# A change to a kernel

A Trainium2 kernel in raw Bass. Each change is traced through the code before it is run; then its result is given, and at the end why.

## The inputs

From the reference program:

~~~python
kernel_name = 'mk_seq_postln_d1_jaxref_r8_03d467'
~~~

The reference program's inputs, by name, type and shape:

~~~text
L0_attn_x: float32 [1, 2048, 128]
L0_attn_W_in: float32 [784, 128]
L0_attn_dt_W: float32 [16, 16]
L0_attn_dt_b: float32 [16]
L0_attn_A_log: float32 [16]
L0_attn_D_param: float32 [16]
L0_attn_W_out: float32 [128, 128]
L0_attn_norm_w: float32 [128]
L0_ffn_keys: float32 [16, 128]
L0_ffn_w1: float32 [16, 512, 128]
L0_ffn_b1: float32 [16, 512]
L0_ffn_w2: float32 [16, 128, 512]
L0_ffn_b2: float32 [16, 128]
L0_ffn_rw: float32 [16, 128]
L0_ffn_rb: float32 [16]
~~~

## The kernel

This version passes the check below. Parts that the changes do not touch are left out, as marked.

~~~python
from contextlib import ExitStack
import numpy as np
import concourse.bass as bass
from concourse import mybir
ALU = mybir.AluOpType
ACT = mybir.ActivationFunctionType
AX_X = mybir.AxisListType.X
F32 = mybir.dt.float32
BF16 = mybir.dt.bfloat16
I32 = mybir.dt.int32
U32 = mybir.dt.uint32
P = 128
D = 128
S = 2048
# ... lines 15 to 17 left out
NC = P // Q
# ... lines 19 to 24 left out
E, TOPK, F = 16, 4, 512
# ... lines 26 to 28 left out
NF, NM = S * TOPK // P, E // 2
NBLK = NF + NM
EARLY = 5
NE = (EARLY * 2 * P * TOPK - E * (P - 1)) // P + 1
# ... lines 33 to 35 left out
WB = F + FB + D
GT = 2
NG = NT // GT
ROW = D + 3 * TOPK
RA, RI, RG = D, D + TOPK, D + 2 * TOPK
SKIP = float(4 * S * TOPK)
# ... lines 42 to 89 left out
def const_table():
# ... lines 91 to 93 left out
    cols["before"] = (p < np.arange(P)[None]) * 1.0
    cols["eids"] = np.tile(np.arange(E), (P, TOPK)) * 1.0
    cols["ebase"] = np.tile(np.arange(E) * S, (P, 1)) * 1.0
    cols["tokid"] = (np.arange(NT)[None] * P + p)[:, :, None] * TOPK + np.arange(TOPK)[None, None] * 1.0
    cols["tokid"] = cols["tokid"].reshape(P, NT * TOPK)
# ... lines 99 to 118 left out
def small_table(dt_b, a_log, d_param, rb, norm_w):
    p = np.arange(P)[:, None]
    def rep(v):
        return np.broadcast_to(v[None, :], (P, v.shape[0]))
    same = (p // Q) == (np.arange(P)[None] // Q)
# ... lines 124 to 129 left out
def block_and_moe(nc, d, debug=None):
    at, _ = const_table()
    with ExitStack() as ctx:
# ... lines 133 to 177 left out
        before = sb("before", [P, P], BF16)
        ones16 = sb("ones16", [P, P], BF16)
        def ring(n, name, shape, dt=F32):
# ... lines 181 to 198 left out
        gd, ge = two("gd", [P, NC, TOPK]), two("ge", [P, NC, TOPK])
        gsum, gr = two("gsum", [P, NC]), two("gr", [P, NC])
        oh, ohs = two("oh", [P, NC, TOPK, E], BF16), two("ohs", [P, NC, TOPK, E])
        base = [sb(f"base{i}", [P, E]) for i in range(2)]
        pos = two("pos", [P, NC, E])
        sli = sb("sli", [P, NT, TOPK], I32)
# ... lines 205 to 226 left out
        sel8 = two("sel8", [P, 2, TOPK])
# ... lines 228 to 238 left out
        y4 = [group_view(w1f, 0, g, TOPK * D) for g in range(NG)]
# ... lines 240 to 245 left out
        late = bank[1]
# ... lines 247 to 257 left out
        def out_rows(q):
            return late[:, q * DE:q * DE + D]
        xrows = nc.dram_tensor("xrows", (E * S, ROW), F32, kind="Internal").ap()
        yrows = nc.dram_tensor("yrows", (S * TOPK, D), F32, kind="Internal").ap()
# ... lines 262 to 286 left out
        sent, sent2 = sems("sent", TOPK), sems("sent_late", TOPK)
# ... lines 288 to 304 left out
        def pair(stage, m_, first=0):
# ... lines 306 to 315 left out
        def _(sp):
# ... lines 317 to 327 left out
            sp.dma_start(xrows.rearrange("(e r) w -> r e w", e=E)[0:P, :, :],
                         zrow[:].unsqueeze(1).broadcast_to([P, E, ROW])).then_inc(zero_out, 16)
# ... lines 330 to 335 left out
            for k in range(TOPK):
                sp.wait_ge(sent[k], 16 * 2 * EARLY)
            def rows_in(s):
# ... lines 339 to 341 left out
                if b.peeled and b.off == NE:
                    sp.wait_ge(tab_done, 2)
                    for k in range(TOPK):
# ... lines 345 to 359 left out
            for g in range(NG):
                sp.dma_start(y4[g], yrows.rearrange("(g t p k) d -> g p t (k d)", g=NG, t=GT, k=TOPK)[g]
# ... lines 362 to 369 left out
        def _(pe):
            mm = pe.matmul
# ... lines 372 to 374 left out
            def dt_products(g):
# ... lines 376 to 378 left out
                for t in range(lo, hi):
                    if t % 4 == 0:
                        pe.wait_ge(ld[f"xT{t // 4}"], 16)
                    m = mm(bank[DT_BANKS[g]][:, t * H:(t + 1) * H], xT_all[:, t * P:(t + 1) * P], wdt[:, :], start=True, stop=True)
                m.then_inc(dtp_mm, 1)
            def decays(g):
# ... lines 385 to 393 left out
                mm(decay_sums(g)[:, 0:w], sm("decay"), dAg, start=True, stop=True)
                for k in range(2):
                    mm(chunk_totals(g, k), chunk[:, k, :], dAg, start=True, stop=True)
                for s in range(2):
                    for q in range(NC):
                        m = mm(decay_sums(g)[s * Q:(s + 1) * Q, w + q * w // 2:w + (q + 1) * w // 2].rearrange(
                            "p (m h) -> p m h", h=H), sm("decay")[:, q * Q:(q + 1) * Q], by_pair[:, :, s, :],
                            start=True, stop=True, skip_group_check=True)
                m.then_inc(dec_mm, 1)
            def key_sums(_):
                pe.wait_ge(kw_dve, 1)
                mm(bank[5][:, 16:16 + E], ones[:, :], kw[:, :], start=True, stop=True).then_inc(ksq_mm, 1)
            def z_products(g):
# ... lines 407 to 409 left out
                for k in range(g * ZG, min(g * ZG + ZG, NT)):
                    pe.wait_ge(xTp_pool, k // 4 + 1)
                    m = mm(bank[Z_BANKS[g]][:, (k - g * ZG) * D:(k - g * ZG + 1) * D], xTp[:, k, :], winT[:, 640:768],
                           start=True, stop=True)
                m.then_inc(z_mm, 1)
            def key_squares(_):
# ... lines 416 to 419 left out
                mm(bank[5][:, 16:16 + E], ones[:, :], ksq[:, :], start=True, stop=True)
                pe.wait_ge(kw_dve, 2)
                mm(bank[5][:, 32:32 + E], wonat[:, :], idkw[:, D:DE], start=True, stop=True).then_inc(ksq_mm, 1)
            def project(t):
                after(s1["b_act"], t)
                pe.wait_ge(s1["cb_act"], t + 1)
                mm(bank[0][:, 0:D], xT_all[:, t * P:(t + 1) * P], winT[:, 0:D], start=True, stop=True)
# ... lines 427 to 431 left out
            def project_cb(t):
# ... lines 433 to 436 left out
                for k, c0 in enumerate((384, 512, 128, 256)):
                    m = mm(bank[2][:, k * P:(k + 1) * P], winT[:, c0:c0 + P], xT_all[:, t * P:(t + 1) * P],
                           start=True, stop=True)
                m.then_inc(s1["cbt_mm"], 1)
            def scores(t):
# ... lines 442 to 447 left out
                for j in range(2):
                    for q in range(NC):
                        for r, b in enumerate(score_banks):
                            rows = slice(r * HR * NS, (r + 1) * HR * NS)
                            m = mm(bank[b][q * Q:(q + 1) * Q, j * P:(j + 1) * P], c_[rows, 2 + j, q * Q:(q + 1) * Q],
                                   cbd[t % 2][rows, j, q, :], start=True, stop=True, skip_group_check=True)
                m.then_inc(s1["sc_mm"], 1)
            def states(t):
                if t == 0:
                    pe.wait_ge(ts_dve, 1)
                pe.wait_ge(s1["b_act"], t + 1)
                after(s1["sm1_dve"], t)
                after(s1["ds_dve"], t // 2)
                for g in range(2 * H // 4):
                    j, r = divmod(g, 4)
                    to = states_at[r * HR * NS:(r + 1) * HR * NS, j * Q:(j + 1) * Q].rearrange("p (a s x) -> p a s x", a=2, s=2)
                    m = mm(to[:, :, t % 2, :], bs[t % 2][:, g * 32:(g + 1) * 32],
                           xz[t % 4][:, g * 32:(g + 1) * 32].rearrange("p (a x) -> p a x", a=2), start=True, stop=True, skip_group_check=True)
                m.then_inc(s1["st_mm"], 1)
            def y_cross(m_):
                if m_ == 0:
                    pe.wait_ge(fE_act, 1)
                    pe.wait_ge(fC_act, 1)
                pe.wait_ge(s1["e_act"], m_ + 1)
                pe.wait_ge(s1["cb_act"], 2 * m_ + 2)
                pe.wait_ge(s1["yit_act"], 2 * m_ + 2)
                for j in range(2):
                    for q in range(NC):
                        for s in range(2):
                            m = mm(bank[5][s * Q:(s + 1) * Q, q * D + j * 64:q * D + (j + 1) * 64],
                                   cb[(2 * m_ + s) % 4][:, j, q * Q:(q + 1) * Q], hs[m_ % 2][:, s * NC + q, j, :],
                                   start=(j == 0 and q == 0), stop=False, skip_group_check=True)
                m.then_inc(s1["yc_mm"], 1)
            def y_intra(t):
                pe.wait_ge(s1["xz_dve"], t + 1)
                if t % 2:
                    pe.wait_ge(s1["yit_act"], t)
                else:
                    after(s1["y_dve"], t // 2)
                if t == 0:
                    pe.wait_ge(kb_done, 1)
                    pe.wait_ge(wo_done0, 2)
                for a in (0, 2, 1, 3):
                    if a < 2:
                        pe.wait_ge(s1[f"sm{a}_dve"], t + 1)
                    for c_ in range(4):
                        h = 4 * a + c_
                        m = mm(turned_y[32 * c_:32 * c_ + NC * HD, a * Q:(a + 1) * Q], xz[t % 4][:, h * NC * HD:(h + 1) * NC * HD],
                               sc[t % 4][:, a % 2 * 8 + a // 2 * 2 + c_ // 2 * 4 + c_ % 2, :], start=True, stop=True, skip_group_check=True)
                m.then_inc(s1["yi_mm"], 1)
            def y_back(m_):
                pick = ident.rearrange("p (c z q w) -> p q c z w", c=4, z=2, q=NC)[:, :, :, 0, :]
                pe.wait_ge(s1["yit_act"], 2 * m_ + 2)
                for a in range(4):
                    for s in range(2):
                        y = bank[5][s * Q:(s + 1) * Q, 0:NC * D].rearrange("p (q a c w) -> p q a c w", q=NC, a=4, c=4)
                        m = mm(y[:, :, a, :, :], yiT[s][:, a * Q:(a + 1) * Q], pick, start=False, stop=(a == 3),
                               skip_group_check=True)
                m.then_inc(s1["y_mm"], 1)
            def skip_products(m_):
                if m_ == 0:
                    pe.wait_ge(wxd_done, 1)
                    pe.wait_ge(wo_done0, 2)
                for q in range(NC):
                    mm(bank[5][:, 256 + q * D:256 + (q + 1) * D], xTp[:, 2 * m_ + q, :], wxd[:, :], start=False, stop=True,
                       skip_group_check=True)
            def y_transpose(m_):
                if m_ == 0:
                    pe.wait_ge(fC_act, 3)
                    pe.wait_ge(ts_dve, 3)
                pe.wait_ge(s1["yg_dve"], m_ + 1)
                after(s1["base_dve"], m_)
                for q in range(NC):
                    m = pe.transpose(late[:, q * D:(q + 1) * D], yg[m_ % 2][:, q, :], ident)
                m.then_inc(s1["yt_mm"], 1)
            def out_product(m_):
                if m_ == 0:
                    pe.wait_ge(wo_done0, 2)
                    pe.wait_ge(ld["idn"], 16)
                pe.wait_ge(s1["yt_act"], m_ + 1)
                for q in range(NC):
                    mm(late[:, q * DE:(q + 1) * DE], xTp[:, 2 * m_ + q, :], idkw[:, :], start=True, stop=False)
                    m = mm(late[:, q * DE:(q + 1) * DE], yT[m_ % 2][:, q, :], woutn[:, :], start=False, stop=True)
                m.then_inc(s1["wo_mm"], 1)
            def positions(m_):
                if m_ == 0:
                    pe.wait_ge(bf_done, 1)
                pe.wait_ge(s1["oh_dve"], m_ + 1)
                if m_ < NP - 2:
# ... lines 537 to 552 stand in the diff
            mm(bank[5][:, 0:H], dtlow[:, 0:D], dtlow[:, D:D + H], start=True, stop=True).then_inc(wc_mm, 1)
            pe.wait_ge(wc_cp, 1)
            pe.wait_ge(ld["small"], 16)
            pe.wait_ge(ones_dve, 1)
            key_sums(0)
            dt_products(0)
            for g in range(NZ - 2):
                z_products(g)
            decays(0)
            for g in range(NZ - 2, NZ):
                z_products(g)
            project_cb(0)
            dt_products(1)
            project(0)
            project_cb(1)
            states(0)
            scores(0)
            decays(1)
            project(1)
            project_cb(2)
            decays(2)
            key_squares(0)
            states(1)
            def early_blocks():
                pe.wait_ge(c1, 13)
                mm(early_tab.rearrange("p (k b) -> p k b", k=2), ones[:, :], dg[:, 0:2, 0:NE], start=True, stop=True
                   ).then_inc(tb0_mm, 1)
            def blocks():
                pe.wait_ge(c2, LINKS_DG)
                mm(bank[5][:, 64:64 + 4 * NBP], ones[:, :], dg[:].rearrange("p k b -> p (k b)"),
                   start=True, stop=True).then_inc(tb_mm, 1)
            for s in range(1, NP):
                tile(scores, 2 * s - 2, first=2)
                pair(y_cross, s - 2, first=0)
                pair(skip_products, s - 2, first=0)
                pair(y_back, s - 2, first=0)
                tile(project_cb, 2 * s, first=4)
                tile(states, 2 * s - 1, first=3)
                tile(y_intra, 2 * s - 2)
                pair(positions, s - 3)
                tile(scores, 2 * s - 1)
                tile(project, 2 * s, first=2)
                pair(y_transpose, s - 2)
                tile(project_cb, 2 * s + 1, first=3)
                pair(out_product, s - 2)
                tile(project, 2 * s + 1, first=3)
                tile(states, 2 * s, first=2)
                tile(y_intra, 2 * s - 1)
            def rows_transpose(b):
                pe.wait_ge(got[b.slot(RB)], b.rows_got(RB))
                if b.had(1):
                    pe.wait_ge(s3["bt_act"], b.back(1).count())
                pe.transpose(turned_rows(), xb[b.slot(RB)][:, 0:D], ident).then_inc(s3["bt_mm"], 1)
            def hidden(b):
                u, w = b.slot(2), w1c[b.slot(RB)]
                pe.wait_ge(s3["bt_act"], b.count())
                pe.wait_ge(s3["w1_dve"], b.count())
                if b.had(2):
                    pe.wait_ge(s3["ht_act"], b.back(2).count())
                if b.mixed():
                    for f in range(FB):
                        for h, wh in enumerate((w, w1d[b.slot(RB)])):
                            m = mm(hidden_bank(u)[:, f * P + h * HB:f * P + (h + 1) * HB], wh[:, f * P:(f + 1) * P],
                                   xbT[u][:, h * HB:(h + 1) * HB], start=True, stop=True, skip_group_check=True)
                    m.then_inc(s3["h_mm"], 1)
                    return
                for f in range(FB):
                    m = mm(hidden_bank(u)[:, f * P:(f + 1) * P], w[:, f * P:(f + 1) * P], xbT[u][:, :], start=True, stop=True)
                m.then_inc(s3["h_mm"], 1)
            def expert_out(b):
                u = b.slot(2)
                if b.mixed():
                    ex = expert_at(mybir.EngineType.PE, b.entry(0))
                    pe.wait_ge(s3["w2_act"], b.off - NF + 1)
                    pe.wait_ge(s3["ht_act"], b.count())
                    pe.wait_ge(s3["yb_dve"], b.back(2).count())
                    for f in range(FB):
                        for h in range(2):
                            m = mm(out_bank(u)[h * HB:(h + 1) * HB, :], hT[u][:, f * P + h * HB:f * P + (h + 1) * HB],
                                   w2d[u][:, f, :] if h else w2s[:, bass.ds(ex, 1), f, :], start=(f == 0), stop=(f == FB - 1),
                                   skip_group_check=True)
# ... lines 634 to 639 left out
                for f in range(FB):
                    m = mm(out_bank(u), hT[u][:, f * P:(f + 1) * P], w2s[:, bass.ds(ex, 1), f, :],
# ... lines 642 to 691 left out
            for g in range(NG):
                mm(bank[g][:, 0:GT * D].rearrange("p (t d) -> p t d", t=GT), ident,
                   rows_all[:, g * GT:(g + 1) * GT, 0:D], start=True, stop=False)
                if g < NG - 1:
                    mm(bank[NG - 1][:, 0:GT * D].rearrange("p (t d) -> p t d", t=GT), ident,
                       rows_all[:, g * GT:(g + 1) * GT, 0:D], start=True, stop=True)
            for g in range(NG):
                pe.wait_ge(y4in[g], 16)
                for k in (2, 3):
                    mm(bank[g][:, 0:GT * D].rearrange("p (t d) -> p t d", t=GT), ident,
                       y4[g][:, :, k * D:(k + 1) * D], start=False, stop=False)
                pe.wait_ge(sf["c_fin"], g + 1)
                mm(bank[g][:, 0:GT * D].rearrange("p (t d) -> p t d", t=GT), ident, s4[g],
                   start=False, stop=True).then_inc(sf["sum_fin"], 1)
        @block.vector
        def _(ve):
# ... lines 708 to 713 left out
            def skip_weights(_):
                ve.wait_ge(ld["win"], 16)
                tt(wxd[:].rearrange("p (h w) -> p h w", h=H), winT[:, 0:D].rearrange("p (h w) -> p h w", h=H),
                   sm("D_param").unsqueeze(2).broadcast_to([P, H, HD]), ALU.mult).then_inc(wxd_done, 1)
# ... lines 718 to 735 left out
            def row_constants(_):
                ve.wait_ge(ld["cst"], 16)
                ve.tensor_copy(before[:], c("before"))
                ve.tensor_copy(ones16[:], ones[:]).then_inc(bf_done, 1)
                ve.tensor_copy(rows_all[:, :, RI:RG], c("tokid").rearrange("p (t k) -> p t k", t=NT))
            def dt_inputs(g):
# ... lines 742 to 744 left out
                tt(dtu[:, lo:hi, :], bank[DT_BANKS[g]][:, lo * H:hi * H].rearrange("p (t h) -> p t h", t=n),
                   sm("dt_b").unsqueeze(1).broadcast_to([P, n, H]), ALU.add).then_inc(dtu_dve, 1)
# ... lines 747 to 749 left out
            def dt_steps(g):
# ... lines 751 to 757 left out
                stt(out=dA[:, lo:hi, :], in0=dts[:, lo:hi, :], scalar=-1.0,
                    in1=expA[:].unsqueeze(1).broadcast_to([P, n, H]), op0=ALU.mult, op1=ALU.mult).then_inc(dA_dve, 1)
# ... lines 760 to 779 left out
            def take_x(t):
# ... lines 781 to 783 left out
                tt(xz[t % 4][:].rearrange("p (h q w) -> p q h w", h=H, q=NC),
                   by_head(bank[0][:, 0:D]).unsqueeze(1).broadcast_to([P, NC, H, HD]),
                   fBz[:, t, :, :].unsqueeze(3).broadcast_to([P, NC, H, HD]), ALU.mult).then_inc(s1["xz_dve"], 1)
# ... lines 787 to 797 left out
            def causal(t, r):
# ... lines 799 to 801 left out
                tt(sc[t % 4][:, r * HH:(r + 1) * HH, :].rearrange("p (b h) i -> p b h i", b=2),
                   two_banks.rearrange("p b (h i) -> p b h i", h=H // 4),
                   sm("causal").unsqueeze(1).unsqueeze(1).broadcast_to([P, 2, H // 4, Q]), ALU.mult).then_inc(s1[f"sm{r}_dve"], 1)
# ... lines 805 to 808 left out
            def y_scale(m_):
# ... lines 810 to 812 left out
                tt(yr[m_ % 2][:].rearrange("p q (h w) -> p q h w", h=H),
                   bank[5][:, 0:NC * D].rearrange("p (q h w) -> p q h w", q=NC, h=H),
                   fC[:, :, m_, :].unsqueeze(3).broadcast_to([P, NC, H, HD]), ALU.mult).then_inc(s1["ys_dve"], 1)
# ... lines 816 to 860 left out
            def key_bias(m_):
                ve.wait_ge(s1["xq_dve"], m_ + 1)
                tt(kbx[m_ % 2][:], kb[:].unsqueeze(1).broadcast_to([P, NC, E]),
                   xq[m_ % 2][:].unsqueeze(2).broadcast_to([P, NC, E]), ALU.add).then_inc(s1["kl_dve"], 1)
            def logits(m_):
                root_of_var(m_)
                ve.wait_ge(s1["kl_dve"], m_ + 1)
                for q in range(NC):
                    m = stt(out=lg[m_ % 2][:, q, :], in0=late[:, q * DE + D:(q + 1) * DE], scalar=rv[m_ % 2][:, q:q + 1],
# ... lines 870 to 881 left out
            def below_best(m_):
                ve.wait_ge(s1["mx_dve"], m_ + 1)
                after(s1["ge_act"], m_ - 1)
                tt(gd[m_ % 2][:], v8[m_ % 2][:, :, 0:TOPK], v8[m_ % 2][:, :, 0:1].broadcast_to([P, NC, TOPK]),
                   ALU.subtract).then_inc(s1["gd_dve"], 1)
            def one_hot(m_):
                ve.wait_ge(s1["ix_dve"], m_ + 1)
                after(s1["pos_mm"], m_ - 1)
                tt(oh[m_ % 2][:], c("eids").rearrange("p (k e) -> p k e", k=TOPK).unsqueeze(1).broadcast_to([P, NC, TOPK, E]),
                   i8[m_ % 2][:, :, 0:TOPK].unsqueeze(3).broadcast_to([P, NC, TOPK, E]), ALU.is_equal).then_inc(s1["oh_dve"], 1)
            def pack_ids(m_):
                ve.wait_ge(s1["ix_dve"], m_ + 1)
                ve.tensor_copy(rows_all[:, 2 * m_:2 * m_ + 2, RA:RI], i8[m_ % 2][:, :, 0:TOPK]).then_inc(s1["pk_dve"], 1)
            def next_base(m_):
                now = c("ebase") if m_ == 0 else base[m_ % 2][:]
                tt(base[(m_ + 1) % 2][:], late[:, 320:320 + E], now, ALU.add).then_inc(s1["base_dve"], 1)
            def place(m_):
# ... lines 899 to 901 left out
                tt(pos[m_ % 2][:], late[:, 288:288 + NC * E].rearrange("p (q e) -> p q e", q=NC),
                   now.unsqueeze(1).broadcast_to([P, NC, E]), ALU.add).then_inc(s1["pl_dve"], 1)
                next_base(m_)
            def slots(m_):
                ve.wait_ge(s1["pl_dve"], m_ + 1)
                tt(ohs[m_ % 2][:], oh[m_ % 2][:], pos[m_ % 2][:].unsqueeze(2).broadcast_to([P, NC, TOPK, E]),
# ... lines 908 to 911 left out
            def gates(m_):
# ... lines 913 to 920 left out
                tt(rows_all[:, 2 * m_:2 * m_ + 2, RG:ROW], ge[m_ % 2][:], gr[m_ % 2][:].unsqueeze(2).broadcast_to([P, NC, TOPK]),
# ... lines 922 to 1098 left out
            def picks():
# ... lines 1100 to 1102 left out
                mark(tt(cnn[:], eeq[:].unsqueeze(1).broadcast_to([P, 2, E]), own[:], ALU.mult))
# ... lines 1104 to 1149 left out
            def ids(b):
# ... lines 1151 to 1156 left out
                stt(out=sel8[u][:], in0=x[:, RA:RI].unsqueeze(1).broadcast_to([P, 2, TOPK]), scalar=eid,
# ... lines 1158 to 1315 left out
        def _(ac):
# ... lines 1317 to 1390 left out
            def yT_copy(m_):
                ac.wait_ge(s1["yt_mm"], m_ + 1)
                after(s1["wo_mm"], m_ - 1)
                act(yT[m_ % 2][:].rearrange("p q d -> p (q d)"), late[:, 0:NC * D], cp).then_inc(s1["yt_act"], 1)
# ... lines 1395 to 1411 left out
            def ids_packed(m_):
                ac.wait_ge(s1["ix_dve"], m_ + 1)
                act(rows_all[:, 2 * m_:2 * m_ + 2, RA:RI], i8[m_ % 2][:, :, 0:TOPK], cp).then_inc(s1["pk_act"], 1)
# ... lines 1415 to 1568 left out
        def _(po):
# ... lines 1570 to 1580 left out
            def send_one(m_, i):
                g, k = 2 * m_ + i // TOPK, i % TOPK
# ... lines 1583 to 1600 left out
            def send(m_):
                ready(m_)
                for i in range(2 * TOPK):
# ... lines 1604 to 1616 left out
            def chunk_factors(g):
# ... lines 1618 to 1621 left out
                po.tensor_tensor(of_chunks, of_chunks, sm("head16").unsqueeze(1).broadcast_to([P, k1 - k0, H]),
# ... lines 1623 to 1632 left out
                for mm_ in range(m0, m1):
                    m = po.tensor_copy(gmx[:, mm_, :].rearrange("p (a w c) -> p a w c", a=4, w=HD),
                                       gm[:, mm_, :, :].rearrange("p c a -> p a c").unsqueeze(2).broadcast_to([P, 4, HD, CP + 1]))
# ... lines 1636 to 1640 left out
            def give(b):
                r = b.slot(RB)
                wait_apart(po, [(s3["yw_act"], b.count()), (s3["id_dve"], b.count())], zero_out, 16)
                po.indirect_dma_start(out=yrows, out_offset=bass.IndirectOffsetOnAxis(ap=idi[r][:, 0:1], axis=0),
                                      in_=yw[r][:, :], in_offset=None, bounds_check=S * TOPK - 1,
                                      oob_is_err=False).then_inc(put[r], 16)
            def last_root():
                po.wait_ge(var_dve, 1)
                po.tensor_tensor(rv[(NP - 1) % 2][:], lnv[(NP - 1) % 2][:], c("mhalf").broadcast_to([P, NC]), ALU.pow
                                 ).then_inc(rv_pool, 1)
            def last_gates():
# ... lines 1652 to 1654 left out
                po.tensor_tensor(ge[m_ % 2][:].rearrange("p q k -> p (q k)"), c("euler").broadcast_to([P, NC * TOPK]),
# ... lines 1656 to 1659 left out
            for i in range(2 * TOPK):
# ... lines 1661 to 1666 left out
            for i in range(2 * TOPK):
# ... lines 1668 to 1702 left out
~~~

## The check

Each version is built for the chip and then run in the instruction-level simulator with its race detector on. The run must end, and the outputs must be finite and agree with the reference within bounds. A version can fail by a data race, a semaphore race, a deadlock, NaN or inf, wrong values, a read of memory that it has not written, or a refusal by the build. The simulator fills memory that was never written with NaN and refuses most reads of bytes that still belong to an earlier tile. The race detector takes semaphore waits and drains, with what follows from them, as order. Queue order serves between TensorE's matmuls and transposes, except in the row-tile case below; on another engine it does not order a compute instruction's write after an earlier compute instruction's read, whatever the distance. It also counts as data races, when nothing orders them, two engines on one PSUM bank and 32-partition quadrant, reads included; two matmuls from different row tiles of one tiling mode into one bank and quadrant; and two Pool instructions in which different Q7 cores both read or both write the same 16 partitions, the cores being counted from each operand's start partition. A wait on an engine's compute instruction covers its earlier compute instructions. Most reads of SBUF or PSUM bytes last written under another tensor's name are refused, padding included.

## Change 1, to the kernel above

~~~diff
--- before.py
+++ after.py
@@ -537,16 +537,18 @@
                     pe.wait_ge(s1["x2_act"], m_ + 1)
                 else:
                     pe.wait_ge(s1["x2_dve"], m_ - NP + 3)
-                for q in range(NC):
-                    for k in range(TOPK):
-                        mm(late[:, 288 + q * E:288 + (q + 1) * E], before[:, :], oh[m_ % 2][:, q, k, :], start=(k == 0),
-                           stop=(q == 0 and k == TOPK - 1))
+                both = oh[m_ % 2]
                 for k in range(TOPK):
-                    mm(late[:, 288 + E:288 + 2 * E], ones16[:, :], oh[m_ % 2][:, 0, k, :], start=False, stop=(k == TOPK - 1))
-                for q in range(NC):
-                    for k in range(TOPK):
-                        m = mm(late[:, 320:320 + E], ones16[:, :], oh[m_ % 2][:, q, k, :], start=(q == 0 and k == 0),
-                               stop=(q == 1 and k == TOPK - 1))
+                    mm(late[:, 288 + E:288 + 3 * E].rearrange("p (c e) -> p c e", c=2), ones16[:, :],
+                       both[:, 0:1, k, :].broadcast_to([P, 2, E]), start=(k == 0), stop=False, skip_group_check=True)
+                mm(late[:, 288:288 + E], before[:, :], both[:, 0, 0, :], start=False, stop=False, skip_group_check=True)
+                mm(late[:, 288 + E:288 + 2 * E], before[:, :], both[:, 1, 0, :], start=False, stop=False, skip_group_check=True)
+                for k in range(1, TOPK):
+                    mm(late[:, 288:288 + 2 * E].rearrange("p (q e) -> p q e", q=NC), before[:, :], both[:, :, k, :], start=False,
+                       stop=(k == TOPK - 1), skip_group_check=True)
+                for k in range(TOPK):
+                    m = mm(late[:, 320:320 + E], ones16[:, :], both[:, 1, k, :], start=False, stop=(k == TOPK - 1),
+                           skip_group_check=True)
                 m.then_inc(s1["pos_mm"], 1)
             pe.wait_ge(turn_set, 1)
             pe.wait_ge(ld["dtlow"], 16)
~~~

### Trace

1. The diff has one hunk, inside `positions(m_)`, after its waits.
 - a. It removes eight `before` matmuls into `late[:, 288+q*E : 288+(q+1)*E]`, four `ones16` matmuls into `late[:, 304:320]`, and eight `ones16` matmuls into `late[:, 320:336]`.
 - b. It adds the name `both = oh[m_ % 2]`.
 - c. It adds four `ones16` matmuls into `late[:, 304:336]`, viewed as [P, 2, 16], from q=0 broadcast twice. The one with k=0 has `start=True`.
 - d. It adds two `before` matmuls for k=0, into 288:304 and 304:320, with `start=False`.
 - e. It adds three `before` matmuls for k=1..3 into 288:320, viewed as [P, 2, 16].
 - f. It adds four `ones16` matmuls into 320:336 from q=1. The last one gives `m` for the unchanged `then_inc(s1["pos_mm"], 1)`.
 - g. The tensors are `late` (bank 1), `oh`, `before` and `ones16`. No semaphore is added or removed.

2. Shapes for b and c. E=16 and TOPK=4. `NC = P // Q`, and the code uses two Q-row halves (`s * Q:(s + 1) * Q` for s in 0, 1), so NC=2. `288 + E : 288 + 3 * E` is 304:336, which is 32 columns, and c=2 gives [128, 2, 16]. `oh` is [P, NC, TOPK, E] in BF16. `both[:, 0:1, k, :]` is [128, 1, 16], and `broadcast_to([P, 2, E])` gives [128, 2, 16] with a step of 0 in the middle. Is that legal as a moving operand? It is a read in SBUF whose partitions come from dim 0, and the later dims are plain element steps. A repeated read has no write hazard. The output addresses are all distinct. The 32 columns are 128 bytes inside one 2 KiB bank. Both factors are bf16, as before.

3. Shapes for d, e and f. `both[:, 0, 0, :]` and `both[:, 1, 0, :]` are [128, 16], matching 16 output columns. `both[:, :, k, :]` is [128, 2, 16] with a middle step of 64 elements, and `late[:, 288:320]` viewed by q is [128, 2, 16]. The order agrees: q=0 goes to 288:304 and q=1 to 304:320. `both[:, 1, k, :]` goes to 320:336. All fit.

4. Written bits, traced from the first matmul. Let O(q,k) be the ones product and B(q,k) the before product.
 - c, k=0, `start=True`, M=128: the Trainium skill (PSUM page) says this clears the bits of the whole 2 KiB bank on every quadrant written, here all four, then overwrites its own columns and sets their bits. After it, 304:336 are set and 288:304 are clear, whatever the previous tile left there.
 - c, k=1..3: these accumulate. 304:320 and 320:336 both hold the sum of O(0,k).
 - d, first matmul: `start=False` onto 288:304. Does it add the previous tile's sum? The bits there were cleared by the start above and no matmul set them since, so it overwrites with B(0,0) and sets the bits.
 - d, second matmul: 304:320 is set, so B(1,0) is added to the ones sum.
 - e, k=1..3: all 32 columns are set, so B(0,k) and B(1,k) are added. Because k=0 was split, no instruction covers a mixture of set and clear columns.
 - f, k=0..3: 320:336 is set, so O(1,k) is added.

5. Compare the totals with the removed code.
 - 288:304: sum of B(0,k) in both versions.
 - 304:320: the old code held B(1,·) plus O(0,·) from `ones16` with `both` q=0. The new code holds the same.
 - 320:336: the old code held O over q=0 and 1. The new code holds O(0,·) from c and O(1,·) from f.
 Could rounding differ with the new order? The operands are 0 or 1 and the sums are small integers in fp32, so they are exact in any order.

6. Does the simulator's group handling accept a column range first written without a start of its own? The passing `y_cross` has `start=(j == 0 and q == 0)`: its q=1 and j=1 writes go to columns which that start cleared but did not write, with `skip_group_check=True`. The outputs come out right with it, which shows the bank-wide clear is followed. Every new matmul carries `skip_group_check=True` too. The last writes to 288:320 (e, k=3) and 320:336 (f, k=3) carry `stop=True`. That closes the question.

7. Does the new start destroy another open group in bank 1? The other bank 1 users shown are `y_transpose`, which is complete in itself, and `out_product`, whose two matmuls per q run `start=True` and then `stop=True`. In trip s the queue runs `pair(positions, s - 3)`, later `pair(y_transpose, s - 2)`, then `pair(out_product, s - 2)`. No group of `out_product` is half done when `positions` runs. Their data (0:288, with DE = 144 from `idkw[:, D:DE]` filling E columns) is not altered by clearing bits. The old code also issued starts here.

8. Write-after-read on 288:336. The first write of `positions(m)` is now 304:336 where it was 288:304. `place(m-1)` reads 288:320 and then `next_base(m-1)` reads 320:336 and increments `base_dve`. `y_transpose(m)` runs `after(s1["base_dve"], m_)`, thus after m base increments, and it stands on the PE queue in trip m+2, before `positions(m)` in trip m+3. For m=0 there is no earlier `place` or `next_base` read. For m=1, base 0 is done. A middle tile such as m=4 needs four increments and has them before trip 7. The last tiles' calls are partly in lines left out, but the function's waits and the bank used are unaltered. The wait on the later base read covers the earlier `place` read on the same engine.

9. Bank conflict with other readers of bank 1. The waits before the hunk, `oh_dve` to m+1 and `x2_act` or `x2_dve`, precede every matmul of old and new alike. The hunk reaches the same bank and quadrants, all 128 partitions, so moving the first column does not change which accesses overlap in time. Among TensorE's own writes, K=128 everywhere here, so there is a single row tile and queue order serves.

10. Readers after the hunk. `m` is the last of f, so `pos_mm` rises once per tile after all writes, as the matmuls complete in order. `one_hot` reuses an `oh` buffer after `after(s1["pos_mm"], m_ - 1)`. Every read of `both` precedes that increment, including c's reads. `before` and `ones16` are covered by `bf_done` at m=0, which is incremented by the `ones16` copy, after the `before` copy on the same queue; both are waited for before the first use.

11. Weighing. No wait, count, or buffer changes. The riskiest new access is the `start=False` write to 288:304. It is closed by the `start=(k == 0)` of the first `ones16` matmul, which clears the whole bank's bits ahead of it on the same queue. The second risk is the zero-step moving operand, a plain free-dimension read. Nothing found leads to a failure, so the forecast is a pass with the same values and fewer matmuls (13 instead of 20).

Verdict before the run: it passes the check (chance of passing: 93 in 100).

### Result

The version passed the check. It also gave the right result on a Trainium2 chip.

## Why change 1 passed

A near version failed with a data race:

~~~text
RaceCondition: Single-core race (core 0)
WRITE(xrows) without proper synchronization with prior op WRITE(xrows) that updates sent2 to 16, but this WRITE only waited on sent2 >= 0. Both are SDMA packets (numbered per (queue, engine) ring, over the whole run, in the order their producers registered them): prior is packet #2 on SWDGE queue 0 (qPoolDynamic) engine 0; current is packet #4 on SWDGE queue 0 (qPoolDynamic) engine 0: same ring (engine 0), but no packet from #2 up to (not including) #4 carries DMB or WB, and a bit on the later packet itself orders nothing before it. Remedy: DMB or WB on the earlier packet (or one between them) [cut]
[cut]
~~~

From that version to this one:

~~~diff
--- before.py
+++ after.py
@@ -542,5 +542,5 @@
                     mm(late[:, 288 + E:288 + 3 * E].rearrange("p (c e) -> p c e", c=2), ones16[:, :],
                        both[:, 0:1, k, :].broadcast_to([P, 2, E]), start=(k == 0), stop=False, skip_group_check=True)
-                mm(late[:, 288:288 + E], before[:, :], both[:, 0, 0, :], start=True, stop=False, skip_group_check=True)
+                mm(late[:, 288:288 + E], before[:, :], both[:, 0, 0, :], start=False, stop=False, skip_group_check=True)
                 mm(late[:, 288 + E:288 + 2 * E], before[:, :], both[:, 1, 0, :], start=False, stop=False, skip_group_check=True)
                 for k in range(1, TOPK):
~~~

The easiest place to break was the reuse of bits in `late`. The first `ones16` matmul has `start=(k == 0)`. By the PSUM page it clears the bits of the whole 2 KiB bank on all four quadrants, then sets those of 304:336. So `before` with `both[:, 0, 0, :]` and `start=False` finds 288:304 clear and overwrites the previous tile's sums. `both[:, 1, 0, :]` adds onto the ones sum in 304:320, and the last four matmuls add onto 320:336. The k=0 pair is split so that no matmul spans set and clear columns.

The near version had `start=True` on that `before` matmul. That cleared the bits of 304:336 again, so the next write overwrote 304:320 and the first q=1 `ones16` write overwrote 320:336. The counts of q=0 were lost from the q=1 positions and from the base carried on by `next_base`. Two tokens of one expert then likely got one slot, and so one row of `xrows`. The message shows WRITE(xrows) against WRITE(xrows) at `sent2`: sends with no wait for the earlier one's completion between them, harmless only while rows are distinct. It does not name the colliding rows. The deciding rule is the skill page's bank-wide clear; the run of the near version fits it.

The trace in hindsight. The forecast was right. Step 4 decided it, by following the bits of each column range from the single start. Step 7 has one false statement: "The other bank 1 users shown are `y_transpose`" and `out_product`. The final sums, `bank[g][:, 0:GT * D]` for g in range(NG), also use bank 1 at g=1; they stand after the tile loop on the same queue, so nothing breaks. The counts recount correctly: 20 matmuls before, 13 after. Step 8 rested on `after`, whose definition is left out, and left the last tiles' calls open. The pass settles for the simulator, and the chip run for the chip's values, that the zero-step moving operand is accepted and that the writes with `start=False` give the right sums.

To carry over. When accumulation groups in one PSUM bank and quadrant are merged or reordered, follow the written bits of each column range from the one `start=True` onward, and check that no later start falls between a partial sum and its next addition. Wrong slot numbers can first show as a race between scatter writes.
